# A change to a kernel

A Trainium2 kernel in raw Bass. Each change is traced through the code before it is run; then its result is given, and at the end why.

## The inputs

From the reference program:

~~~python
kernel_name = 'mk_seq_preln_d2_jaxref_r4_515e0a'
~~~

The reference program's inputs, by name, type and shape:

~~~text
L0_attn_x: float32 [4, 1024, 256]
L0_attn_W_in: float32 [256, 1024]
L0_attn_W_A: float32 [512, 16]
L0_attn_W_B: float32 [512, 16]
L0_attn_W_C: float32 [512, 16]
L0_attn_W_out: float32 [512, 256]
L0_attn_norm_w: float32 [512]
L0_ffn_gate_w: float32 [8, 256]
L0_ffn_gate_b: float32 [8]
L0_ffn_w1: float32 [8, 256, 512]
L0_ffn_b1: float32 [8, 512]
L0_ffn_w2: float32 [8, 512, 256]
L0_ffn_b2: float32 [8, 256]
L1_attn_W_qkv: float32 [768, 256]
L1_attn_W_o: float32 [256, 256]
L1_ffn_Wr: float32 [256, 16]
L1_ffn_Wg: float32 [16, 256, 128]
L1_ffn_Wu: float32 [16, 256, 128]
L1_ffn_Wd: float32 [16, 128, 256]
L1_ffn_Sg: float32 [256, 256]
L1_ffn_Su: float32 [256, 256]
L1_ffn_Sd: float32 [256, 256]
~~~

## The kernel

This version passes the check below. Parts that the changes do not touch are left out, as marked.

~~~python
import concourse.bass as bass
from concourse import mybir
from contextlib import ExitStack
FP32 = mybir.dt.float32
FP32R = mybir.dt.float32r
BF16 = mybir.dt.bfloat16
U32 = mybir.dt.uint32
ALU = mybir.AluOpType
ACT = mybir.ActivationFunctionType
AXX = mybir.AxisListType.X
P = 128
H = P // 2
BATCH, SEQ, DM = 4, 1024, 256
TOK = BATCH * SEQ
NT = TOK // P
TPB = SEQ // P
# ... lines 17 to 112 left out
def front(nc, sb, pb, sem, c, x_in, w_in_dram, w_abc_dram, w_out_dram, norm_w_dram, x1_dram, w_gate_dram, gate_b_dram,
          gathered, kept, E, fetch):
    ident, mhalf, one, neg_one, causal4 = c["ident"], c["mhalf"], c["one"], c["neg_one"], c["causal4"]
    B4, C = BATCH, TPB
# ... lines 117 to 164 left out
    r_token = sb("r_token", [P, C, B4, 2])
# ... lines 166 to 237 left out
    def of_chunk(tile, ch):
        return tile[:].rearrange("p (b k) i -> p b k i", k=C)[:, :, ch, :]
    def live(ch):
        return 0 <= ch < C
    with nc.Block(no_gpsimd_drain=True) as block:
        @block.sync
        def _(sp):
# ... lines 245 to 264 left out
            for ch in range(C):
                store(ch)
                if ch + 3 < C:
# ... lines 268 to 275 left out
            for s in range(2):
                sp.wait_ge(x1_stored[s], 16 * (C // 2))
            sp.wait_ge(padded, 32 * E)
        @block.gpsimd
        def _(pool):
# ... lines 281 to 316 left out
            nc.gpsimd.iota(r_token[:], pattern=[[2 * P, C], [2 * SEQ, B4], [1, 2]], base=0, channel_multiplier=2,
# ... lines 318 to 322 left out
            for k in range(C + 3):
# ... lines 324 to 351 left out
            for s in range(2):
                pool.wait_ge(scattered[s], 32 * B4 * (C // 2))
        @block.vector
        def _(dve):
# ... lines 356 to 420 left out
                dve.wait_ge(st_done, q + 1)
                nc.vector.scalar_tensor_tensor(out=state[:], in0=state[:], scalar=decay[:, q % 2:q % 2 + 1],
                                               in1=ps_s[:].rearrange("p b t -> p (b t)"), op0=ALU.mult,
                                               op1=ALU.add).then_inc(state_ready, 1)
            def measure_x1(q, b):
                n = B4 * q + b
                r_norm_chain.at(n)
                dve.wait_ge(x1_ready, n + 1)
                r_norm_chain.link(nc.vector.bn_stats(r_stats[:, b, :], x1[:, q % 2, b, :]))
                r_norm_chain.step(nc.vector.bn_aggr(r_mean_var[:, b, :], r_stats[:, b, :]))
            def spread_x1(r):
                r_norm_chain.wait()
                nc.vector.tensor_scalar(r_var_eps[:], r_mean_var[:, :, 1], LN_EPS, None, ALU.add).then_inc(r_var_ready, 1)
            def normalise_x1(r, b):
                if b == 0:
                    dve.wait_ge(r_rstd_ready, r + 1)
                    wait(dve, scattered[r % 2], 32 * B4 * (r // 2))
                    nc.vector.tensor_copy(r_xn[:, r % 2, :, :, DM], r_token[:, r]).then_inc(r_placed, 1)
                nc.vector.tensor_scalar(r_xn[:, r % 2, b, :, 0:DM], x1[:, r % 2, b, :].unsqueeze(1).broadcast_to([P, 2, DM]), r_mean_var[:, b, 0:1],
                                        r_rstd[:, b:b + 1], ALU.subtract, ALU.mult).then_inc(r_xn_ready, 1)
            def sort(r):
                sort_chain.at(r)
                dve.wait_ge(logits_done, r + 1)
                nc.vector.tensor_tensor(logits[:], ps_logits, gate_b[:].unsqueeze(1).broadcast_to([P, B4, E]),
                                        ALU.add).then_inc(logits_taken, 1)
                dve.wait_ge(logits_taken, r + 1)
                for b in range(B4):
                    sort_chain.step(nc.vector.max(best[:, b, :], logits[:, b, :]))
                sort_chain.wait()
                wait(dve, exp_ready, r)
                nc.vector.tensor_tensor(shifted[:], best[:], best[:, :, 0:1].broadcast_to([P, B4, E]),
                                        ALU.subtract).then_inc(shifted_ready, 1)
            def choose(r):
                top_chain.at(r)
                for b in range(B4):
                    top_chain.step(nc.vector.max_index(best_at[:, b, :], best[:, b, :], logits[:, b, :]))
                top_chain.wait()
                top_chain.link(nc.vector.tensor_copy(best_f[:], best_at[:, :, 0:2]))
                top_chain.link(nc.vector.tensor_tensor(hot[:].rearrange("p b i e -> p (b i) e"),
                                                       experts[:].unsqueeze(1).broadcast_to([P, 2 * B4, E]),
                                                       best_f[:].rearrange("p b i -> p (b i)").unsqueeze(2).broadcast_to([P, 2 * B4, E]),
                                                       ALU.is_equal))
                wait(dve, rank_done, r)
                nc.vector.tensor_tensor(both[:, 0:B4], hot[:, :, 0, :], hot[:, :, 1, :], ALU.add).then_inc(both_ready, 1)
            def weights(r):
                soft_chain.at(r)
                dve.wait_ge(exp_ready, r + 1)
                soft_chain.link(nc.vector.reduce_sum(total[:], expd[:], AXX))
                soft_chain.link(nc.vector.reciprocal(inv[:], total[:]))
                nc.vector.tensor_tensor(of_chunk(prob_all, r), expd[:, :, 0:2], inv[:].unsqueeze(2).broadcast_to([P, B4, 2]),
                                        ALU.mult).then_inc(kept_ready, 1)
            def place(u):
                place_chain.at(u)
                dve.wait_ge(rank_done, u + 1)
                wait(dve, row_ready, 2 * u)
                nc.vector.tensor_tensor(row[:], free_row[:].unsqueeze(1).broadcast_to([P, B4, E]),
                                        ps_rank[:, 0:B4 * E].rearrange("p (b e) -> p b e", e=E), ALU.add).then_inc(row_ready, 1)
                dve.wait_ge(row_ready, 2 * u + 1)
                nc.vector.tensor_tensor(free_row[:], free_row[:], ps_rank[:, B4 * E:(B4 + 1) * E], ALU.add).then_inc(row_ready, 1)
                place_chain.link(nc.vector.tensor_tensor(hot_row[:], hot[:], row[:].unsqueeze(2).broadcast_to([P, B4, 2, E]), ALU.mult))
                place_chain.link(nc.vector.reduce_sum(pos_f[:], hot_row[:], AXX))
                wait(dve, scattered[u % 2], 32 * B4 * (u // 2))
                nc.vector.tensor_copy(pos[:, u % 2], pos_f[:]).then_inc(pos_ready, 1)
            measure_x(0)
            for b in range(B4):
                normalise_x(0, b)
            dve.wait_ge(w_out_loaded, 32)
            for j in range(KI):
                nc.vector.tensor_scalar(w_out[:, j, :], w_out[:, j, :], norm_w[:, j:j + 1], None, ALU.mult).then_inc(w_steps, 1)
            dve.wait_ge(c["ready"], 6)
            dve.wait_ge(zeroed, 8)
            dve.wait_ge(set_up, 11)
            dve.wait_ge(w_gate_loaded, 32)
            for k in range(C + 3):
                q, r, u = k - 1, k - 2, k - 3
                if live(q):
                    operands(q)
                if live(q - 1) and live(q):
                    update_state(q - 1)
                if live(r):
# ... lines 501 to 507 stand in the diff
                if live(q):
                    keep_scores(q)
                if live(r):
                    for b in range(B4):
# ... lines 512 to 518 stand in the diff
                if live(k + 1):
                    measure_x(k + 1)
                if live(q):
                    sum_squares(q, 1)
                if live(k + 1):
                    normalise_x(k + 1, 0)
                if live(q):
                    mean_square(q, 0)
                if live(k + 1):
                    normalise_x(k + 1, 1)
                if live(k):
                    gate(k, 3)
                if live(q):
                    add(q, 0)
# ... lines 533 to 539 stand in the diff
                    sum_squares(q, 2)
# ... lines 541 to 559 stand in the diff
            nc.vector.tensor_copy(pad_row[:], free_row[0:1, :]).then_inc(list_ready, 1)
            chain.link(nc.vector.tensor_tensor(count[:], free_row[:], region[:], ALU.subtract))
            chain.link(nc.vector.tensor_scalar(count_i[:], count[:], float(P - 1), None, ALU.add))
            chain.link(nc.vector.tensor_scalar(count_i[:], count_i[:], P.bit_length() - 1, None, ALU.logical_shift_right))
            chain.link(nc.vector.tensor_copy(n_tiles[:], count_i[:]))
            chain.step(nc.vector.tensor_scalar(room[:], n_tiles[:], -float(P), float(CAP), ALU.mult, ALU.add))
            chain.link(nc.vector.tensor_tensor_scan(end[:], one_e[:], n_tiles[:], 0.0, ALU.mult, ALU.add))
            chain.link(nc.vector.tensor_scalar(passed[:, 0], end[:], place_no[:], None, ALU.is_le))
            chain.link(nc.vector.tensor_tensor(passed[:, 1], passed[:, 0], room[:], ALU.mult))
            chain.link(nc.vector.reduce_sum(sums_of[:], passed[:], AXX))
            nc.vector.tensor_scalar(entry[:, 0:1], sums_of[:, 0:1], float(E - 1), None, ALU.min).then_inc(entry_ready, 1)
            nc.vector.scalar_tensor_tensor(out=entry[:, 1:2], in0=place_no[:], scalar=float(P), in1=sums_of[:, 1:2], op0=ALU.mult,
                                           op1=ALU.add).then_inc(entry_ready, 1)
            dve.wait_ge(list_done, 1)
            nc.vector.tensor_copy(tile_list[:], ps_list[0:1, :, 0:n_list]).then_inc(list_ready, 1)
            dve.wait_ge(kept_ready, C)
            dve.wait_ge(list_ready, 2)
        @block.scalar
        def _(act):
            def copy_x(k, b):
                n = B4 * k + b
                act.wait_ge(tx_done, n + 1)
                wait(act, xz_done, 2 * (n - 1))
                nc.scalar.activation(xnt[:, n % 2], ps_ta[:, 0:KD, :], ACT.Copy).then_inc(xnt_ready, 1)
            def gate_a(k, b):
                n = B4 * k + b
                act.wait_ge(xz_done, 2 * n + 1)
                wait(act, gated_ready, n - 1)
                nc.scalar.activation(sig_a[:, n % 2, :], ps_h[0][:], ACT.Sigmoid).then_inc(sig_ready, 1)
            def gate_z(k, b):
                n = B4 * k + b
                act.wait_ge(xz_done, 2 * n + 2)
                wait(act, xi_ready, n - 1)
                nc.scalar.activation(sig_z[:, n % 2, :], ps_h[1][:], ACT.Sigmoid).then_inc(sig_ready, 1)
            def copy_xi(k, b):
                n = B4 * k + b
                act.wait_ge(xit_done, n + 1)
                wait(act, abc_done, n - 1)
                nc.scalar.activation(xit[:, n % 2], ps_ta[:], ACT.Copy).then_inc(xit_ready, 1)
            def copy_abc(k, b):
                n = B4 * k + b
                act.wait_ge(abc_done, n + 1)
                wait(act, bx_ready, 5 * (k - 1))
                nc.scalar.activation(abc[:, k % 2, b, :], ps_abc, ACT.Copy).then_inc(abc_ready, 1)
            def exp_a(q):
                act.wait_ge(clipped, q + 1)
                wait(act, cum_done, q)
                nc.scalar.activation(ea[:, :, 0:NS], a_clip[:], ACT.Exp).then_inc(ea_ready, 1)
            def soften(u):
                act.wait_ge(shifted_ready, u + 1)
                wait(act, kept_ready, u)
                nc.scalar.activation(expd[:], shifted[:], ACT.Exp).then_inc(exp_ready, 1)
            def exp_sums(q):
                act.wait_ge(cum_done, q + 1)
                wait(act, bx_ready, 5 * q)
                wait(act, state_ready, q - 1)
                nc.scalar.activation(e_inv[:].rearrange("p b n -> p (b n)"), ps_cum[:, 0:S4], ACT.Exp,
                                     scale=-1.0).then_inc(exps_ready, 1)
                nc.scalar.activation(e_all[:].rearrange("p i b n -> p (i b n)"), ps_cum[:, S4:5 * S4],
                                     ACT.Exp).then_inc(exps_ready, 1)
                nc.scalar.activation(decay[:, q % 2:q % 2 + 1], ps_cum[:, 5 * S4:5 * S4 + 1], ACT.Exp).then_inc(exps_ready, 1)
            def copy_bxt(q):
                act.wait_ge(bxt_done, q + 1)
                wait(act, s_done, q)
                nc.scalar.activation(bxt[:], ps_tb[:, 0, :], ACT.Copy).then_inc(bxt_ready, 1)
            def copy_c0(q):
                act.wait_ge(c0_done, q + 1)
                nc.scalar.activation(c0t[:], ps_tb[:], ACT.Copy).then_inc(c0_ready, 1)
            def copy_c1(q):
                act.wait_ge(c1_done, q + 1)
                nc.scalar.activation(c1t[:], ps_tb[:, :, H:P], ACT.Copy).then_inc(c1_ready, 1)
            def copy_cp(q):
                act.wait_ge(cp_done, q + 1)
                wait(act, y_done, B4 * q)
                nc.scalar.activation(cpt[:], ps_tb[:], ACT.Copy).then_inc(cp_ready, 1)
            def take(q, b):
                n = B4 * q + b
                act.wait_ge(y_done, n + 1)
                wait(act, o_done, n - 1)
                nc.scalar.activation(ys[:, n % 2], ps_y[:], ACT.Copy).then_inc(ys_ready, 1)
# ... lines 640 to 647 left out
            for k in range(C + 3):
# ... lines 649 to 707 left out
        def _(pe):
# ... lines 709 to 826 left out
            def weigh(r, half):
                if half == 0:
                    pe.wait_ge(r_xnt_ready, 2 * r + 2)
                    if live(r + 2):
                        pe.wait_ge(abc_ready, B4 * (r + 2) + 2)
                    elif r + 2 == C:
                        pe.wait_ge(exps_ready, 3 * C)
                    else:
                        pe.wait_ge(logits_taken, r)
                elif live(r + 2):
                    pe.wait_ge(abc_ready, B4 * (r + 3))
                else:
                    wait(pe, row_ready, 2 * r)
                for b in range(half * 2, half * 2 + 2):
                    for kd in range(KD):
                        last = nc.tensor.matmul(ps_logits[:, b, :], r_xnt[:, kd, b, :], w_gate[:, kd, :],
                                                start=(kd == 0), stop=(kd == KD - 1))
                if half == 1:
                    last.then_inc(logits_done, 1)
            def rank(u):
                pe.wait_ge(both_ready, u + 1)
                if live(u + 3):
                    pe.wait_ge(abc_ready, B4 * (u + 3) + 2)
                elif u + 3 > C:
                    pe.wait_ge(logits_taken, u + 1)
                tiles = both[:].rearrange("p b e -> p (b e)")
                nc.tensor.matmul(ps_rank, earlier[:], tiles, start=True, stop=False)
                for j in range(1, B4 + 1):
                    last = nc.tensor.matmul(ps_rank[:, j * E:], all_ones[:], tiles[:, 0:(B4 + 1 - j) * E], start=False, stop=(j == B4))
                last.then_inc(rank_done, 1)
            pe.wait_ge(c["ready"], 6)
            turn_x(0, 0)
            pe.wait_ge(w_in_loaded, 16)
            for k in range(C + 3):
                q, r, u = k - 1, k - 2, k - 3
                if live(k):
                    go_in(k, 0, 0)
                if live(q):
                    turn_bx(q)
                if live(k):
                    turn_x(k, 1)
                    go_in(k, 0, 1)
                if live(q):
                    turn_c0(q)
                if live(k):
                    go_in(k, 1, 0)
                if live(q):
                    turn_c1(q)
                if live(k):
                    go_in(k, 1, 1)
                    turn_xi(k, 0)
                if live(q):
                    score(q)
                    turn_cp(q)
                if live(k):
                    turn_x(k, 2)
                    if k == 0:
                        pe.wait_ge(w_abc_loaded, 16)
                    states(k, 0)
                    go_in(k, 2, 0)
                if live(q):
                    if q == 0:
                        pe.wait_ge(w_steps, KI)
                    scan(q, 0)
                if live(k):
                    turn_xi(k, 1)
                    go_in(k, 2, 1)
                    turn_x(k, 3)
                if live(r):
                    turn_x1(r, 0)
                if live(q):
                    scan(q, 1)
                if live(k):
                    states(k, 1)
                if live(q):
                    go_out(q, 0)
                if live(r):
                    turn_x1(r, 1)
                if live(k):
                    go_in(k, 3, 0)
                    turn_xi(k, 2)
# ... lines 908 to 915 stand in the diff
                    states(k, 2)
                if live(q):
                    go_out(q, 1)
                if live(k):
                    turn_xi(k, 3)
                if live(q):
                    scan(q, 3)
                if live(k):
# ... lines 924 to 931 stand in the diff
                    cumulate(k)
                if live(q):
                    go_out(q, 3)
                if live(q + 1) and live(q):
                    new_state(q)
            pe.wait_ge(entry_ready, 2)
            for i in range(2):
                last = nc.tensor.matmul(ps_list[0:1, i, :], entry[:, i:i + 1], ident[:], start=True, stop=True)
            last.then_inc(list_done, 1)
RING = 6
def run_experts(nc, sb, pb, sem, c, name, E, gathered, outputs, kept, up, down, weights, late, by_row=False):
    ident = c["ident"]
    n_list = 2 * NT + E - 1
    width, w_up, b_up = up
    blocks, w_down, b_down = down
    hidden = blocks * P
    relu = b_up is not None
    tiles = kept["tiles"]
    x_t = sb(name + "x_t", [P, RING, gathered.shape[1]])
    xt = sb(name + "xt", [P, 2, KD, P])
    h = sb(name + "h", [P, 2, hidden])
    ht = sb(name + "ht", [P, 2, blocks, P])
    y = sb(name + "y", [P, RING, DM])
    if by_row:
        place, spare = sb(name + "place", [P, n_list], U32), sb(name + "spare", [P, n_list])
        place_taken, spare_ready = sem(name + "place_taken"), sem(name + "spare_ready")
    if not relu:
        sig = sb(name + "sig", [P, 2, hidden])
        act_g = sb(name + "act_g", [P, 2, hidden])
    ps_x = pb(name + "ps_x", [P, KD, P])
    ps_h = [pb(f"{name}ps_h{s}", [P, width]) for s in range(2)]
    ps_ht = [pb(f"{name}ps_ht{s}", [P, blocks, P]) for s in range(2)]
    ps_y = [pb(f"{name}ps_y{s}", [P, DM]) for s in range(2)]
    x_loaded = [sem(f"{name}x_loaded{s}") for s in range(RING)]
    stored = [sem(f"{name}stored{s}") for s in range(RING)]
    xt_done, xt_ready, h_done, sig_ready, gated, h_ready, ht_done, ht_ready, y_done, y_ready = (sem(name + n) for n in (
        "xt_done", "xt_ready", "h_done", "sig_ready", "gated", "h_ready", "ht_done", "ht_ready", "y_done", "y_ready"))
    def entries(eng, t, what, top):
        n = min(4, n_list - t)
        return nc.values_load_multi_w_load_instructions(
            tiles[0:1, what, t:t + n], engines=[eng.engine], min_val=0, max_val=top,
            skip_runtime_bounds_check_because="every entry of the list is a minimum with this bound, or made from one")[1]
    def live(t):
        return 0 <= t < n_list
    with nc.Block(no_gpsimd_drain=True) as block:
        @block.sync
        def _(sp):
            row = {}
            def load(t):
                if t % 4 == 0:
                    row.update(enumerate(entries(sp, t, 1, E * CAP + (E - 1) * P), t))
                wait(sp, xt_done, t - RING + 1)
                if by_row:
                    wait(sp, place_taken, t - RING + 1)
                sp.dma_start(x_t[:, t % RING, :], gathered[bass.ds(row[t], P), :]).then_inc(x_loaded[t % RING], 16)
            for t in range(n_list):
                load(t)
        if by_row:
            @block.gpsimd
            def _(pool):
                def send(t):
                    pool.wait_ge(place_taken, t + 1)
                    pool.wait_ge(y_ready, t + 1)
                    nc.gpsimd.indirect_dma_start(out=outputs[:, :], out_offset=bass.IndirectOffsetOnAxis(ap=place[:, t:t + 1], axis=0),
                                                 in_=y[:, t % RING, :], in_offset=None).then_inc(stored[t % RING], 16)
                nc.gpsimd.iota(spare[:], pattern=[[P, n_list]], base=2 * TOK, channel_multiplier=1,
                               allow_small_or_imprecise_dtypes=True).then_inc(spare_ready, 1)
                for t in range(n_list):
                    send(t)
                for s in range(RING):
                    pool.wait_ge(stored[s], 16 * len(range(s, n_list, RING)))
        @block.tensor
        def _(pe):
            expert = {}
            def look_up(t):
                expert.update(enumerate(entries(pe, t, 0, E - 1), t))
            def turn_x(t):
                pe.wait_ge(x_loaded[t % RING], 16 * (t // RING) + 16)
                wait(pe, xt_ready, t)
                for j in range(KD):
# ... lines 1012 to 1034 left out
            pe.wait_ge(*weights)
# ... lines 1036 to 1047 left out
        def _(dve):
# ... lines 1049 to 1068 left out
            def take_place(t):
                dve.wait_ge(x_loaded[t % RING], 16 * (t // RING) + 16)
                nc.vector.tensor_tensor(place[:, t:t + 1], x_t[:, t % RING, DM:DM + 1], spare[:, t:t + 1], ALU.min).then_inc(place_taken, 1)
            dve.wait_ge(*weights)
# ... lines 1073 to 1113 left out
def run_wide_experts(nc, sb, pb, sem, c, E, gathered, outputs, kept, w1_dram, b1_turned, w_down, b_down, weights):
# ... lines 1115 to 1126 left out
    place, spare = sb("m0_place", [P, n_list], U32), sb("m0_spare", [P, n_list])
# ... lines 1128 to 1141 left out
    def live(t):
        return 0 <= t < n_list
    with nc.Block(no_gpsimd_drain=True) as block:
# ... lines 1145 to 1162 left out
        def _(pool):
            def send(t):
                pool.wait_ge(place_taken, t + 1)
                pool.wait_ge(y_ready, t + 1)
                nc.gpsimd.indirect_dma_start(out=outputs[:, :], out_offset=bass.IndirectOffsetOnAxis(ap=place[:, t:t + 1], axis=0),
# ... lines 1168 to 1175 left out
        def _(pe):
# ... lines 1177 to 1202 left out
            pe.wait_ge(*weights)
# ... lines 1204 to 1213 left out
        def _(dve):
# ... lines 1215 to 1226 left out
            def take_place(t):
                dve.wait_ge(x_loaded[t % RING], 16 * (t // RING) + 16)
                nc.vector.tensor_tensor(place[:, t:t + 1], x_t[:, t % RING, DM:DM + 1], spare[:, t:t + 1], ALU.min).then_inc(place_taken, 1)
            dve.wait_ge(*weights)
# ... lines 1231 to 1297 left out
    def live(g):
        return 0 <= g < groups
# ... lines 1300 to 1509 left out
def attention(nc, sb, pb, sem, c, q_first, k_first, first_loaded, qkt_dram, vs, total, heads_dram, inv_dram):
# ... lines 1511 to 1545 left out
    chunks, place, diagonals = [], {}, []
    for n, together in enumerate(order):
        pieces, col = [], 0
        for kc, h in together:
            q0, width = region[kc, h]
            pieces.append((kc, q0, col, width))
            place[kc, h] = (n, n * STC + col, q0)
# ... lines 1553 to 1595 left out
    def live(p):
        return 0 <= p < pairs
    with nc.Block(no_gpsimd_drain=True) as block:
# ... lines 1599 to 1709 left out
        def _(pe):
# ... lines 1711 to 1741 left out
            def average(p, r):
# ... lines 1743 to 1745 left out
                pe.wait_ge(exp_ready, NX * p + max(NST * head + place[kc, q0 // STC][0] + 1 for head, kc, q0, *_ in steps))
# ... lines 1747 to 1749 left out
                for g, (head, kc, q0, width, col) in enumerate(steps):
                    _, at, first = place[kc, q0 // STC]
# ... lines 1752 to 1784 left out
def back(nc, sb, pb, sem, c, E, heads_dram, inv_dram, res_dram, gathered, w_o_dram, w_gate_dram, total, xnt,
# ... lines 1786 to 1855 left out
    def live(g):
        return 0 <= g < NG
# ... lines 1858 to 1863 left out
    with nc.Block(no_gpsimd_drain=True) as block:
# ... lines 1865 to 1940 left out
        def _(dve):
# ... lines 1942 to 1972 left out
            def choose(g):
                tiles = range(g * G, (g + 1) * G)
                these = slice(g * G, (g + 1) * G)
                dve.wait_ge(logits_done, g + 1)
                nc.vector.tensor_copy(logits[:, these, :], ps_logits[g % 2]).then_inc(logits_taken, 1)
                top_chain.at(g)
                dve.wait_ge(logits_taken, g + 1)
                for t in tiles:
                    top_chain.step(nc.vector.max(best[:, t, :], logits[:, t, :]))
                top_chain.wait()
                for j, t in enumerate(tiles):
                    top_chain.step(nc.vector.max_index(best_at[:, j, :], best[:, t, :], logits[:, t, :]))
                top_chain.wait()
                top_chain.link(nc.vector.tensor_copy(best_all[:, these, :], best_at[:, :, 0:2]))
                top_chain.link(nc.vector.tensor_tensor(hot[:].rearrange("p j i e -> p (j i) e"),
                                                       experts[:].unsqueeze(1).broadcast_to([P, 2 * G, E]),
                                                       best_all[:, these, :].rearrange("p j i -> p (j i)").unsqueeze(2).broadcast_to([P, 2 * G, E]),
                                                       ALU.is_equal))
                wait(dve, rank_done, g)
                nc.vector.tensor_tensor(both[:, 0:G], hot[:, :, 0, :], hot[:, :, 1, :], ALU.add).then_inc(both_ready, 1)
# ... lines 1993 to 2004 left out
            def place(g):
                place_chain.at(g)
                dve.wait_ge(rank_done, g + 1)
                wait(dve, row_ready, 2 * g)
                nc.vector.tensor_tensor(row[:], free_row[:].unsqueeze(1).broadcast_to([P, G, E]),
                                        ps_rank[:, 0:G * E].rearrange("p (j e) -> p j e", e=E), ALU.add).then_inc(row_ready, 1)
                dve.wait_ge(row_ready, 2 * g + 1)
                nc.vector.tensor_tensor(free_row[:], free_row[:], ps_rank[:, G * E:(G + 1) * E], ALU.add).then_inc(row_ready, 1)
                place_chain.link(nc.vector.tensor_tensor(hot_row[:], hot[:], row[:].unsqueeze(2).broadcast_to([P, G, 2, E]), ALU.mult))
                place_chain.link(nc.vector.reduce_sum(pos_f_all[:, g * G:(g + 1) * G, :], hot_row[:], AXX))
                nc.vector.tensor_copy(pos[:, g * G:(g + 1) * G, :], pos_f_all[:, g * G:(g + 1) * G, :]).then_inc(pos_ready, 1)
# ... lines 2016 to 2018 left out
            for tick in range(NG + 3):
# ... lines 2020 to 2024 left out
                if live(tick - 3):
                    place(tick - 3)
                if adding(tick) is not None:
                    add_shared(adding(tick))
                if live(tick - 2):
                    choose(tick - 2)
# ... lines 2031 to 2092 left out
        def _(pe):
# ... lines 2094 to 2108 left out
            def weigh(g):
                pe.wait_ge(xt_ready, g + 1)
                wait(pe, logits_taken, g - 1)
                for j in range(G):
                    for kd in range(KD):
                        last = nc.tensor.matmul(ps_logits[g % 2][:, j, :], xnt[:, kd, (g * G + j) * P:(g * G + j + 1) * P], w_gate[:, kd, :],
                                                start=(kd == 0), stop=(kd == KD - 1))
                last.then_inc(logits_done, 1)
            def rank(g):
                pe.wait_ge(both_ready, g + 1)
                tiles = both[:].rearrange("p j e -> p (j e)")
                nc.tensor.matmul(ps_rank, earlier[:], tiles, start=True, stop=False)
                for j in range(1, G + 1):
                    last = nc.tensor.matmul(ps_rank[:, j * E:], all_ones[:], tiles[:, 0:(G + 1 - j) * E], start=False, stop=(j == G))
                last.then_inc(rank_done, 1)
# ... lines 2124 to 2145 left out
            for tick in range(NG + 3):
# ... lines 2147 to 2150 left out
                if live(tick - 3):
                    rank(tick - 3)
                if going_up(tick) is not None:
                    go_up(going_up(tick))
                if live(tick - 1):
                    if tick == 1:
                        pe.wait_ge(w_loaded, 16)
                    weigh(tick - 1)
# ... lines 2159 to 2164 left out
def finish(nc, sb, pb, sem, c, outputs, kept, total, xnt, weights, out_dram):
    w_up, w_down, w_loaded = weights
# ... lines 2167 to 2186 left out
    def live(k):
        return 0 <= k < NS
# ... lines 2189 to 2281 left out
def build(nc, x, w_in, w_abc, w_out, norm_w, gate_w, gate_b, w1, b1, w2, b2, w_qkv, w_o, rope, w_route, w_gu, w_d,
# ... lines 2283 to 2310 left out
    with ExitStack() as whole:
# ... lines 2312 to 2316 left out
        with ExitStack() as first:
# ... lines 2318 to 2322 left out
            with ExitStack() as weights:
                wsb = lambda n, s, d=FP32: weights.enter_context(nc.sbuf_tensor(n, s, d))
# ... lines 2325 to 2373 left out
def load_shared(eng, weights, sg, su, sd):
    w_up, w_down, loaded = weights
# ... lines 2376 to 2418 left out
~~~

## The check

Each version is built for the chip and then run in the instruction-level simulator with its race detector on. The run must end, and the outputs must be finite and agree with the reference within bounds. A version can fail by a data race, a semaphore race, a deadlock, NaN or inf, wrong values, a read of memory that it has not written, or a refusal by the build. The simulator fills memory that was never written with NaN and refuses most reads of bytes that still belong to an earlier tile.

## Change 1, to the kernel above

~~~diff
--- before.py
+++ after.py
@@ -501,7 +501,7 @@
                     spread_x1(r)
                 if live(k):
                     gate(k, 0)
-                if live(u):
+                if live(u) and u < C - 2:
                     choose(u)
                 if live(k):
                     gate(k, 1)
@@ -512,7 +512,7 @@
                         normalise_x1(r, b)
                 if live(k):
                     gate(k, 2)
-                if live(u):
+                if live(u) and u < C - 2:
                     weights(u)
                 if live(q):
                     sum_squares(q, 0)
@@ -533,7 +533,7 @@
                 if live(k + 1):
                     normalise_x(k + 1, 2)
                     normalise_x(k + 1, 3)
-                if live(u):
+                if live(u) and u < C - 2:
                     place(u)
                 if live(q):
                     measure_x1(q, 0)
@@ -541,19 +541,27 @@
                     mean_square(q, 1)
                     add(q, 1)
                     measure_x1(q, 1)
+                if k >= C and live(r):
+                    sort(r)
+                    choose(r)
                 if live(k):
                     clip(k)
                 if live(q):
                     sum_squares(q, 3)
                     mean_square(q, 2)
-                if live(r):
+                if live(r) and k < C:
                     sort(r)
                 if live(q):
                     add(q, 2)
                     mean_square(q, 3)
                     measure_x1(q, 2)
+                if k >= C and live(r):
+                    place(r)
+                if live(q):
                     add(q, 3)
                     measure_x1(q, 3)
+                if k >= C and live(r):
+                    weights(r)
             chain = Chain(dve, list_steps, 9)
             chain.at(0)
             dve.wait_ge(row_ready, 2 * C)
@@ -908,8 +916,10 @@
                     go_in(k, 3, 1)
                 if live(r):
                     weigh(r, 0)
-                if live(u):
+                if live(u) and u < C - 2:
                     rank(u)
+                if live(r) and k >= C:
+                    weigh(r, 1)
                 if live(q):
                     scan(q, 2)
                 if live(k):
@@ -924,8 +934,10 @@
                     states(k, 3)
                 if live(q):
                     go_out(q, 2)
-                if live(r):
+                if live(r) and k < C:
                     weigh(r, 1)
+                if live(r) and k >= C:
+                    rank(r)
                 if live(k + 1):
                     turn_x(k + 1, 0)
                 if live(k):
~~~

### Trace

1. Diff by hunk, with C = TPB = 8 and k from 0 to 10.
   - DVE hunks 1 to 3: `choose(u)`, `weights(u)` and `place(u)` run only for u = 0..5. They touch best_at, hot, both, expd, prob_all, row, free_row and pos.
   - DVE hunk 4: at k = 8 (r = 6) and k = 9 (r = 7), `sort(r)`, `choose(r)`, `place(r)` and `weights(r)` run inside the same tick. `add(q, 3)` gets its own `live(q)` guard.
   - PE hunk 5: `rank(u)` runs only for u < 6. `weigh(r, 1)` moves ahead of `scan(q, 2)` for k >= 8.
   - PE hunk 6: the late `weigh(r, 1)` runs only for k < 8. `rank(r)` is added after `go_out(q, 2)`.

2. Coverage. `choose`, `place` and `weights` run for u = 0..5 at k = 3..8, then for 6 at k = 8 and 7 at k = 9: eight calls in rising order. `sort` runs for 0..5 at k = 2..7, then for 6 and 7. `rank` and `weigh` also give eight each. At k = 10, r = 8 is not live, so nothing runs. `dve.wait_ge(row_ready, 2 * C)` = 16 and `kept_ready` >= 8 are met. Each chain's `.at` sees the same sequence 0..7.

3. DVE order at k = 8: spread_x1(6), choose(5), normalise_x1(6), weights(5), sum_squares(7,0) and (7,1), mean_square(7,0), add(7,0), place(5), then adds up to (7,1), sort(6), choose(6), sum_squares(7,3), add(7,2), place(6), add(7,3), weights(6). PE order: turn_x1(6,*), weigh(6,0), rank(5), weigh(6,1), scan(7,2), go_out(7,1), scan(7,3), go_out(7,2), rank(6), go_out(7,3).

4. Can the earlier `weigh(6, 1)` lock up? It takes `wait(pe, row_ready, 2 * r)` = 12, the second increment of place(5). place(5) needs rank_done 6, and rank(5) stands just before on PE. What DVE does before place(5) reaches only batch 1 of scan and batch 0 of go_out, both issued earlier on PE. sum_squares(7,2) comes after place(5). No printed cycle arises. weights(5) needs soften(5) on ACT, whose place in the tick is left out.

5. Can sort(6) to place(6) lock up? sort(6) needs logits_done 7 from weigh(6,1). The add(7,1) ahead of it needs go_out(7,1), which follows weigh(6,1) without needing sort(6). rank(6) waits both_ready 7 from choose(6), then logits_taken 7 from `elif u + 3 > C` (9 > 8). place(6) waits rank_done 7. The add(7,2) ahead of it uses go_out(7,2), which PE issues before rank(6); mean_square(7,3), also ahead of it, needs go_out(7,3), which follows rank(6), but rank(6) itself needs only choose(6) and sort(6), both earlier on DVE. The two queues interleave consistently.

6. ACT was not edited. weights(6) waits exp_ready 7, given by `soften(6)`. If soften still runs at u = k - 3, it runs in ACT's tick 9. Its waits are shifted_ready 7 (sort(6), earlier) and kept_ready 6 (weights(5), earlier). Could ACT tick 9 stand on something from DVE tick 9 before soften(6), such as a root for r = 7 after `spread_x1(7)`? That would be a cycle. Lines 649 to 707 are left out, so this cannot be closed. weights(6) is last in the DVE tick, so all DVE work of tick 8 is already issued. soften(7) in tick 10 needs shifted_ready 8 and kept_ready 7, both from DVE work ahead of weights(7).

7. Single buffers on DVE. choose(6) rewrites hot. Its earlier reader, the hot_row product of place(5), is linked before reduce_sum. `wait(dve, rank_done, r)` = 6 guards both. sort(6) rewrites best and logits after choose(5)'s `top_chain.wait()`. shifted is guarded by `wait(dve, exp_ready, r)` = 6. sort(7) waits exp_ready 7, and weights(6) has already waited for it. expd is rewritten by soften(6) only after kept_ready 6. sort(7) changes best after choose(6) has finished. These orders stand.

8. Bank questions, taking ps_logits and ps_rank as sharing a bank, as the waits suggest (allocations are left out). weigh(6,1) writes after row_ready 12, so both ps_rank reads of place(5) are over. rank(6) writes after logits_taken 7, so the sort(6) read is over. The `start=True` of rank(5) between the weigh halves clears bits, not data, over its zero region by the Trainium skill's PSUM page; the (6,0) groups are already closed, so their values survive.

9. weigh(7,0) at k = 9 waits logits_taken 7 and r_xnt_ready 16, with no row_ready 14. place(6) now precedes it and reads ps_rank. Is that read ordered? r_xnt(7) comes from normalise_x1(7) on DVE, queued after place(6). The skill's PSUM page calls the VectorE queue strict FIFO. More firmly, place(6)'s two ps_rank reads are followed by linked operations and by weights(6), whose chain waits for later DVE operations. A later DVE completion reaches PE through r_xnt_ready. The direct wait is absent, so this order is transitive. weigh(7,1) takes row_ready 14 directly, and rank(7) takes logits_taken 8.

10. Slots. place(6) waits scattered[0] >= 384 (chunks 0, 2, 4) before writing pos[:, 0]. normalise_x1(6) already waited for that value. place(7) waits scattered[1] >= 384 and uses the other slot; chunk 5's position and probability are ready in tick 8. Scatter of 6 reads pos slot 0 and r_xn slot 0; DVE tick 9 writes slot 1. The order of row sums is still 5, 6, 7, so positions are the same. prob_all is indexed by chunk.

11. Operands: no new instruction form, shape or memory appears. `live(q)` closed at k = 9 skips add(8,3), and `place(7)` has its own guard. Space does not change.

12. Weighing. The printed semaphores balance and the PE and DVE orders are acyclic. The riskiest new access is weigh(7,0) against place(6)'s ps_rank reads, closed through `r_xnt_ready, 2 * r + 2` and DVE order. The residual doubt is where ACT places `soften`: a deadlock needs it behind the work of r = 7. Nothing printed shows that, so a pass is forecast.

Verdict before the run: it passes the check (chance of passing: 77 in 100).

### Result

The version passed the check.

## Why change 1 passed

A near version deadlocked:

~~~text
DeadlockException: Deadlock detected!
simulate(): machine quiescent with 42 timeline(s) still parked — deadlock:
  core 0 I-102: parked on SemWait { wait: SyncWait { sync_type: semaphore, id: 165, ant_name: Some("p_x1_ready"), wait_mode: sem_ge_imm, wait_value: Some(32), wait_reg: None }, receive_overhead_ns: 0 }
  core 0 I-1634: parked on SemWait { wait: SyncWait { sync_type: semaphore, id: 182, ant_name: Some("p_rank_done"), wait_mode: sem_ge_imm, wait_value: Some(6), wait_reg: None }, receive_overhead_ns: 11 }
[cut]
~~~

From that version to this one:

~~~diff
--- before.py
+++ after.py
@@ -917,8 +917,8 @@
                 if live(r):
                     weigh(r, 0)
+                if live(u) and u < C - 2:
+                    rank(u)
                 if live(r) and k >= C:
                     weigh(r, 1)
-                if live(u) and u < C - 2:
-                    rank(u)
                 if live(q):
                     scan(q, 2)
~~~

The easiest place to break is in the second half of tick k = 8 on the tensor queue, between `weigh(6, 0)` and `scan(7, 2)`. There `weigh(6, 1)` takes the branch `wait(pe, row_ready, 2 * r)`, which is 12. The twelfth increment is the second one in `place(5)`, and `place(5)` begins with `dve.wait_ge(rank_done, u + 1)`, which is 6. Only `rank(5)` gives that value. In this version `rank(u)` is issued before the moved `weigh(r, 1)`. `rank(5)` needs only `both_ready` 6 at this tick, from `choose(5)`, so the chain can run.

The near version issues `weigh(6, 1)` first. The tensor queue stops at `row_ready` 12 with `rank(5)` behind it, so `place(5)` can never get `rank_done` 6. The message shows exactly that wait: `p_rank_done` parked at 6. The other printed wait, `p_x1_ready` at 32, is likely a victim: `add(7, 3)` stands after `place(5)` on the vector queue. The parked `row_ready` wait is not among the printed lines; that it stands in the cut part is inferred from the code.

The deciding rule comes from the code: a wait at the head of an engine's in-order stream must not need an increment that depends on an instruction behind it in that stream.

On a chip. No chip run of this version is shown, and a pass in the simulator leaves that open.

The trace in hindsight. The forecast was right. Step 4 decided it: it computed `row_ready` 12, named `place(5)` and `rank_done` 6, and noted that `rank(5)` stands just before on PE. Step 5 closed the second loop, through `rank(6)` and `place(6)`. Step 6 rested on the left-out ACT loop and guessed where `soften` stands; the passing run settles that no deadlock arises there. Step 8 rested on left-out PSUM allocations, and step 9 assumed the same shared bank; the run reported no race there. Step 12 named the `ps_rank` reads as the riskiest access, while the near run shows how much hangs on the order closed in step 4.

To carry over. When one stage of a software pipeline is pulled earlier only for the last ticks, recompute the value of each wait in its tail branch and check that every instruction of that same engine that is needed to reach it is issued ahead of the wait.
